# A change to a kernel

A Trainium2 kernel in Tile. Each change is traced through the code before it is run; then its result is given, and at the end why.

## The inputs

From the reference program:

~~~python
kernel_name = 'mk_gps_d2_gnn_r16_65ac3d'
~~~

The reference program's inputs, by name, type and shape:

~~~text
x: float32 [1250, 768]
src: int32 [21250]
dst: int32 [21250]
L0_gnn_W1: float32 [768, 768]
L0_gnn_a_src1: float32 [4, 192]
L0_gnn_a_dst1: float32 [4, 192]
L0_gnn_b1: float32 [768]
L0_gnn_W2: float32 [768, 768]
L0_gnn_a_src2: float32 [4, 192]
L0_gnn_a_dst2: float32 [4, 192]
L0_gnn_b2: float32 [768]
L0_mix_qkv_w: float32 [2304, 768]
L0_mix_qkv_b: float32 [2304]
L0_mix_proj_w: float32 [768, 768]
L0_mix_proj_b: float32 [768]
L0_mix_rf: float32 [256, 96]
L0_ffn_router_w: float32 [4, 768]
L0_ffn_router_b: float32 [4]
L0_ffn_w1: float32 [4, 768, 1536]
L0_ffn_b1: float32 [4, 1536]
L0_ffn_w2: float32 [4, 1536, 768]
L0_ffn_b2: float32 [4, 768]
L0_ffn_ln_g: float32 [768]
L0_ffn_ln_b: float32 [768]
L1_gnn_W1: float32 [768, 768]
L1_gnn_att_src1: float32 [768]
L1_gnn_att_dst1: float32 [768]
L1_gnn_b1: float32 [768]
L1_gnn_W2: float32 [768, 768]
L1_gnn_att_src2: float32 [768]
L1_gnn_att_dst2: float32 [768]
L1_gnn_b2: float32 [768]
L1_mix_Wq: float32 [768, 768]
L1_mix_bq: float32 [768]
L1_mix_Wk: float32 [768, 768]
L1_mix_bk: float32 [768]
L1_mix_Wv: float32 [768, 768]
L1_mix_bv: float32 [768]
L1_mix_Wo: float32 [768, 768]
L1_mix_bo: float32 [768]
L1_ffn_router_w: float32 [8, 768]
L1_ffn_w1: float32 [8, 128, 768]
L1_ffn_w2: float32 [8, 768, 128]
~~~

## The kernel

This version passes the check below. Parts that the changes do not touch are left out, as marked.

~~~python
import math
from contextlib import ExitStack
import concourse.bass as bass
import concourse.tile as tile
from concourse import mybir
from concourse.masks import make_identity
from concourse._compat import with_exitstack
F32 = mybir.dt.float32
F32R = mybir.dt.float32r
F16 = mybir.dt.float16
BF = mybir.dt.bfloat16
I32 = mybir.dt.int32
U16 = mybir.dt.uint16
AF = mybir.ActivationFunctionType
OP = mybir.AluOpType
AX = mybir.AxisListType
N = 1250
P = 125
T = 10
D = 768
KD = 6
HALF = D // 2
BANK = 512
WH = KD * HALF
CH = 2 * P
TGRP = [(0, 4), (4, 4), (8, 2)]
UGRP = [(0, 4), (4, 3), (7, 3)]
NCOLS = [(0, 418), (418, 416), (834, 416)]
SLOT = T * 772
CHUNKS = [(2 * i, 2) for i in range(5)]
NEG = -1.0e30
EPS = 1e-5
RS = -(1024 / 27) ** (1 / 7)
RSEED = 1597463007 - 2.0 ** 30 - 2.0 ** 22 * math.log2(-RS)
NE = 21250 // P
WIN = [(max(0, 17 * t - 2), min(NE, 17 * t + 19)) for t in range(T)]
def row(ap, parts, off, n):
    return bass.AP(tensor=ap.tensor, offset=ap.offset + off, ap=[[0, parts], [1, n]])
class Pair:
    def __init__(self, h, l):
        self.h, self.l = h, l
    def __getitem__(self, i):
        return Pair(self.h[i], self.l[i])
    def view(self, s, **k):
        return Pair(self.h.rearrange(s, **k), self.l.rearrange(s, **k))
def R(ap):
    return ap.bitcast(F32R)
def F(ap):
    return ap.bitcast(F32)
@with_exitstack
def kernel_body(ctx: ExitStack, tc: tile.TileContext, a, out: bass.AP):
    nc = tc.nc
    V, S, G, PE = nc.vector, nc.scalar, nc.gpsimd, nc.tensor
    uid = [0]
    def nm(s):
        uid[0] += 1
        return f"{s}_{uid[0]}"
    def pool(name, bufs=1, **k):
        return tc.tile_pool(name=nm(name), bufs=bufs, reuse_waits="tile", **k)
    def psum_pool():
        return pool("psum", 1, space=bass.MemoryType.PSUM)
    const = ctx.enter_context(pool("const"))
    big = ctx.enter_context(pool("big"))
    wpool = ctx.enter_context(pool("wpool", 2))
    rawp = ctx.enter_context(pool("rawp"))
    dram = ctx.enter_context(pool("dram", space=bass.MemoryType.DRAM))
    ident = const.tile([128, 128], F32, name="ident")
    make_identity(nc, ident)
    identp = ident[:P, :P]
    ones = const.tile([128, 128], F32, name="ones")
    V.memset(ones, 1.0)
    lower = const.tile([128, 8, 8], F32, name="lower")
    G.memset(lower, 1.0)
    G.affine_select(out=lower, in_=lower, compare_op=OP.is_gt, fill=0.0, base=0,
                    pattern=[[1, 8], [-1, 8]], channel_multiplier=0)
    identr = const.tile([8, 8], F32, name="identr")
    V.tensor_copy(R(identr), ident[:8, :8])
    def selrow(r, k):
        return R(identr)[:k, r:r + 1].to_broadcast([k, P])
    mask_d = dram.tile([2, T, P, N], BF, name="mask_d")
    cnt_d = dram.tile([2, P, T, N], U16, name="cnt_d")
    x_d = dram.tile([T, P, D], F32, name="x_d")
    x2_d = dram.tile([T, P, D], F32, name="x2_d")
    x_t = a["x"].rearrange("(t p) d -> t p d", p=P)
    psum = [None]
    def bank(tag):
        p, tags = psum[0]
        if isinstance(tags[tag], str):
            tag = tags[tag]
        return p.tile([128, BANK], F32, tag=tag, name=nm(tag), bufs=tags[tag])
    class psums:
        def __init__(self, **tags):
            self.tags = tags
        def __enter__(self):
            self.cm = psum_pool()
            self.old = psum[0]
            psum[0] = (self.cm.__enter__(), self.tags)
        def __exit__(self, *e):
            psum[0] = self.old
            return self.cm.__exit__(*e)
    def slot(tag, shape, name):
        n = 1
        for v in shape[1:]:
            n *= v
        t = big.tile([128, SLOT], F32, tag=tag, name=nm(name))
        v = t[:shape[0], :n]
        if len(shape) == 3:
            v = v.rearrange("p (a b) -> p a b", a=shape[1])
        elif len(shape) == 4:
            v = v.rearrange("p (a b c) -> p a b c", a=shape[1], b=shape[2])
        return v
    def half(tag, shape, name):
        n = 1
        for v in shape[1:]:
            n *= v
        t = big.tile([128, SLOT // 2], F32, tag=tag, name=nm(name))
        v = t[:shape[0], :n]
        if len(shape) == 3:
            return v.rearrange("p (a b) -> p a b", a=shape[1])
        return v.rearrange("p (a b c) -> p a b c", a=shape[1], b=shape[2])
    class XT:
        def __init__(self, halves):
            self.halves = halves
        def k(self, k):
            return self.halves[k // 3][:, k % 3]
    def xT_half(j, name):
        return Pair(*[R(half(f"B{j}{q}", [128, 3, N], name)) for q in range(2)])
    def xT_pair(name):
        return XT([xT_half(j, name) for j in range(2)])
    def mm3(o, steps, start=True, stop=True, **k):
        n = 3 * len(steps)
        i = 0
        for x, y in steps:
            for l, r in ((x.h, y.h), (x.h, y.l), (x.l, y.h)):
                PE.matmul(o, l, r, start=start and i == 0, stop=stop and i == n - 1, **k)
                i += 1
    def lowpart(o, x, h, eng):
        eng.tensor_sub(o, x, h)
    def raw_weight(src, rp=rawp, **k):
        w = rp.tile([128, WH], F32, tag="raw", name=nm("raw"), **k)
        n = src.shape[1] * src.shape[2]
        nc.sync.dma_start(w[:, :n].rearrange("p (a b) -> p a b", a=src.shape[1]), src)
        return w, n
    def split_weight(raw, n, low=(V, G), into=None):
        if into is None:
            w = wpool.tile([128, 2, WH], F32, tag="w", name=nm("w"))
            into = w[:, 0], w[:, 1]
        h, l = into
        for i, eng in enumerate(low):
            s = slice(i * n // 2, (i + 1) * n // 2)
            S.copy(R(h[:, s]), raw[:, s])
            lowpart(R(l[:, s]), raw[:, s], h[:, s], eng)
        return Pair(R(h[:, :n]), R(l[:, :n]))
    def colhalf(m, j):
        return m[:, j * HALF:(j + 1) * HALF].rearrange("(k p) n -> p k n", p=128)
    def weight(m, j, rp=rawp, **k):
        return split_weight(*raw_weight(colhalf(m, j), rp), **k).view("p (k n) -> p k n", k=KD)
    def transpose3(src, dst, n0, relu=False, tag="tr"):
        ps = bank(tag)
        for i in range(3):
            PE.transpose(ps[:, i * P:(i + 1) * P], src[:, i * 128:(i + 1) * 128], identp)
        o = dst[:, :, n0:n0 + P]
        v = ps[:, :3 * P].rearrange("p (i n) -> p i n", i=3)
        if relu:
            S.activation(o.h, v, AF.Relu)
            V.scalar_tensor_tensor(o.l, v, 0.0, F(o.h), op0=OP.max, op1=OP.subtract)
        else:
            S.copy(o.h, v)
            V.tensor_sub(o.l, v, F(o.h))
    def transpose_pair(src, dst, n0):
        for j in range(2):
            transpose3(src[:, j * HALF:(j + 1) * HALF], dst.halves[j], n0)
    def ln_stats(lp, tiles):
        rs = lp.tile([P, 2, len(tiles)], F32, tag="ln_rs", name=nm("ln_rs"), bufs=2)
        for i, x in enumerate(tiles):
            st = lp.tile([P, 2, 6], F32, tag="ln_st", name=nm("ln_st"), bufs=4)
            mv = lp.tile([P, 2], F32, tag="ln_mv", name=nm("ln_mv"), bufs=4)
            rr = lp.tile([P, 2], F32, tag="ln_rr", name=nm("ln_rr"), bufs=4)
# ... lines 179 to 182 left out
            V.tensor_scalar_add(ve, ve, EPS)
            V.tensor_scalar(r.bitcast(I32), ve.bitcast(I32), 1, None, op0=OP.logical_shift_right)
            V.tensor_scalar(r.bitcast(I32), r.bitcast(I32), -1.0, 1597463007.0, op0=OP.mult, op1=OP.add)
            for k in (3.0, 12.0, 768.0):
# ... lines 187 to 191 left out
    class Norm:
        def __init__(self, lp):
            self.lp = lp
            self.half = lp.tile([P, T, 2], F32, name=nm("ln_half"))
            self.nm, self.ve, self.r, self.w, self.b = [lp.tile([P, T], F32, name=nm("ln")) for _ in range(5)]
            self.junk = lp.tile([P, D], BF, name=nm("ln_junk"))
        def squares(self, x, t):
            V.tensor_scalar(self.nm[:, t:t + 1], self.half[:, t, 0:1], self.half[:, t, 1:2], -1.0 / D,
                            op0=OP.add, op1=OP.mult)
            S.activation(self.junk, x, AF.Square, bias=self.nm[:, t:t + 1], accum_out=self.ve[:, t:t + 1])
# ... lines 202 to 205 left out
            def square():
                if t1 == t0 + 1:
                    V.scalar_tensor_tensor(w, r, v, r, op0=OP.mult, op1=OP.mult)
                else:
                    V.tensor_mul(w, r, r)
                    V.tensor_mul(w, w, v)
# ... lines 212 to 217 left out
        def apply(self, o, x, t):
            S.activation(o, x, AF.Identity, bias=self.b[:, t:t + 1], scale=self.r[:, t:t + 1])
    def normalize(o, x, rs, i):
        S.activation(o, x, AF.Identity, bias=rs[:, 1, i:i + 1], scale=rs[:, 0, i:i + 1])
    def rows3(o, xT, n0, w, n=None):
        mm3(o, [(xT.k(k)[:, n0:n0 + P], w[:, k, :]) for k in range(KD)])
    def cols3(o, w, c0, m, xT, n0, n):
        mm3(o, [(w[:, k, c0:c0 + m], xT.k(k)[:, n0:n0 + n]) for k in range(KD)])
    def bias_row(r, b1, b2):
        nc.sync.dma_start(r[0], row(b1, P, 0, D))
        nc.sync.dma_start(r[1], row(b2, P, 0, D))
        G.tensor_add(r[0], r[0], r[1])
        return r[0]
    def project(mp, tag, ttag, bufs, att, wo, brow, src, put):
        for t in range(T):
            xin = mp.tile([P, D], F32, tag=tag, name=nm("xin"), bufs=bufs[0])
# ... lines 234 to 236 left out
            for j in range(2):
                at = mp.tile([128, 2, 3, P], F32, tag=ttag, name=nm("attT"), bufs=bufs[1])
# ... lines 239 to 246 left out
    def top2(rp, v, sel, parts, g, n):
        va = v.unsqueeze(2).to_broadcast([parts, g, n, n])
        vb = v.unsqueeze(3).to_broadcast([parts, g, n, n])
        gt = rp.tile([parts, g, n, n], F32, name=nm("gt"))
        eq = rp.tile([parts, g, n, n], F32, name=nm("eq"))
        rank = rp.tile([parts, g, n], F32, name=nm("rank"))
        V.tensor_tensor(gt, va, vb, op=OP.is_gt)
        V.tensor_tensor(eq, va, vb, op=OP.is_equal)
        V.tensor_mul(eq, eq, lower[:parts, :n, :n].unsqueeze(1).to_broadcast([parts, g, n, n]))
        V.tensor_add(gt, gt, eq)
        V.tensor_reduce(rank, gt, AX.X, OP.add)
        V.tensor_scalar(sel, rank, 1.5, None, op0=OP.is_lt)
    class Gat:
        def __init__(self, gs, H, names):
            self.H, self.C, self.gs = H, D // H, gs
            self.W, self.asd, self.add = [a[n] for n in names]
            self.mx = gs.tile([P, T, H], F32, name=nm("mx"))
            self.sdc = gs.tile([P, T, 2 * H], F32, name=nm("sdc"))
            self.s2 = gs.tile([P, T, H], F32, name=nm("s2"))
            self.s8 = gs.tile([P, T, H], F32, name=nm("s8"))
            self.ab = gs.tile([P, T, 2, H], F32, name=nm("ab"))
            self.wa = gs.tile([128, 2, KD, 2, max(1, H // 2)], F32, name=nm("wa"))
            self.wzt = gs.tile([128, 2, KD, 2 * H], F32, name=nm("wz"))
        def vectors(self, ga, ap, js=(0, 1), **ak):
# ... lines 271 to 273 left out
            for j in js:
                w, n = raw_weight(colhalf(self.W, j))
                w = w.rearrange("p (k h c) -> p k h c", k=KD, h=nh)
                arow = ap.tile([128, 2, HALF], F32, name=nm("arow"), **ak)
                for s, v in enumerate((self.asd, self.add)):
                    nc.sync.dma_start(arow[:, s, :], row(v, 128, j * HALF, HALF))
                av = arow.rearrange("p s (h c) -> p s h c", h=nh)
                for s in range(2):
                    for k in range(KD):
                        for h in range(nh):
                            junk = ga.tile([128, HALF], BF, tag="wjunk", name=nm("wjunk"), bufs=1)
# ... lines 285 to 299 left out
        def load(self, kw=({}, {})):
            self.ws = [weight(self.W, j, **k) for j, k in enumerate(kw)]
        def terms(self, gm, xT, x0, t0, nt, rows="bc", tmp=None):
            H = self.H
            n = nt * P
            m = n + n % 2
            ps = bank("mm")
            cols3(ps[:2 * H, :m], self.wz, 0, 2 * H, xT, x0, m)
            tp, tk = tmp or (gm, {"bufs": 1})
            sf, sh, sl = [tp.tile([P, m], F32, name=nm("sf"), **({"tag": f"sf{i}"} | tk))[:2 * H] for i in range(3)]
            S.copy(sf, ps[:2 * H, :m])
            V.tensor_copy(R(sh), sf)
            V.tensor_sub(R(sl), sf, sh)
            ps = bank("bc")
            for i in range(nt):
                PE.transpose(ps[:P, i * 2 * H:(i + 1) * 2 * H], sf[:, i * P:(i + 1) * P], ident[:2 * H, :2 * H])
            V.tensor_copy(self.sdc[:, t0:t0 + nt, :], ps[:P, :nt * 2 * H].rearrange("p (i h) -> p i h", i=nt))
            ss = self.sdc[:, t0:t0 + nt, :H]
            V.tensor_scalar_mul(self.s2[:, t0:t0 + nt], ss, 0.2)
            V.tensor_sub(self.s8[:, t0:t0 + nt], ss, self.s2[:, t0:t0 + nt])
            sr = gm.tile([P, H, n], F32, tag="srow", name=nm("srow"), bufs=1)
            for h in range(H):
                ps = bank(rows)
                for q, v in enumerate((sh, sl)):
                    PE.matmul(ps[:P, :m], selrow(h, 2 * H), R(v), start=(q == 0), stop=(q == 1))
                S.copy(sr[:, h, :], ps[:P, :n])
            return gm, sr, t0, n
        def maxes(self, gm, sr, t0, n, d0=0, d1=T):
            H = self.H
            for d in range(d0, d1):
                mk = gm.tile([P, n], BF, tag="mk", name=nm("mk"), bufs=2 if H > 1 else 4)
                nc.sync.dma_start(mk, mask_d[0, d, :, t0 * P:t0 * P + n])
                mt = gm.tile([P, H], F32, tag="mt", name=nm("mt"), bufs=3)
                for h in range(H):
                    junk = gm.tile([P, n], BF, tag="junk", name=nm("junk"), bufs=1)
                    o = self.mx[:, d, h:h + 1] if t0 == 0 else mt[:, h:h + 1]
                    V.tensor_tensor_reduce(junk, mk, sr[:, h, :], 1.0, -3.0e38, op0=OP.add, op1=OP.max, accum_out=o)
                if t0:
                    V.tensor_max(self.mx[:, d, :], self.mx[:, d, :], mt)
        def shifts(self, d0=0, d1=T):
            dv, mx, ab = self.sdc[:, d0:d1, self.H:], self.mx[:, d0:d1], self.ab[:, d0:d1]
            V.tensor_add(mx, mx, dv)
            V.scalar_tensor_tensor(mx, mx, 0.2, mx, op0=OP.mult, op1=OP.max)
            V.tensor_sub(ab[:, :, 0, :], dv, mx)
            V.scalar_tensor_tensor(ab[:, :, 1, :], dv, 0.2, mx, op0=OP.mult, op1=OP.subtract)
        def features(self, hh, xT, x0, t, js=(0, 1), tag="mm"):
            for j in js:
                ps = bank(tag)
                rows3(ps[:P, :HALF], xT, x0, self.ws[j])
                if self.H > 1:
                    S.copy(hh[j][:, t, :, :self.C], ps[:P, :HALF].rearrange("p (h c) -> p h c", c=self.C))
                else:
                    o = hh[j][:, t, :HALF]
                    S.copy(o.h, ps[:P, :HALF])
                    V.tensor_sub(o.l, ps[:P, :HALF], F(o.h))
        def aggregate(self, gw, cnt, hh, d0, nd, emit, rtag="bc"):
            H, C = self.H, self.C
            n = nd * P
            m = n + n % 2
            abT = gw.tile([2 * H, 2, m], F32, tag="abT", name=nm("abT"), bufs=1)
            if m > n:
                V.tensor_scalar_mul(R(abT[:, :, n:]), ones[:2 * H, :2].unsqueeze(2), 0.0)
            ps = bank(rtag)
            for i in range(nd):
                PE.transpose(ps[:2 * H, i * P:(i + 1) * P], self.ab[:, d0 + i].rearrange("p s h -> p (s h)"), identp)
            S.copy(R(abT[:, 0, :n]), ps[:2 * H, :n])
            V.tensor_sub(R(abT[:, 1, :n]), ps[:2 * H, :n], abT[:, 0, :n])
            for h in range(H):
                rows = [gw.tile([P, n], F32, tag="rows", name=nm("rows"), bufs=3) for _ in range(2)]
                for s in range(2):
                    ps = bank(rtag)
                    for q in range(2):
                        PE.matmul(ps[:P, :m], selrow(s * H + h, 2 * H), R(abT[:, q, :]),
                                  start=(q == 0), stop=(q == 1))
                    S.copy(rows[s], ps[:P, :n])
                dif = gw.tile([P, n], F32, tag="dif", name=nm("dif"), bufs=1)
                G.tensor_sub(dif, rows[0], rows[1])
                acc = [bank("acc") for _ in range((nd + 1) // 2 if H > 1 else 2 * nd)]
                for t in range(T):
                    e = gw.tile([P, n], F32, tag="e", name=nm("e"), bufs=5 if H > 1 else 4)
# ... lines 380 to 387 left out
                    if H > 1:
                        for i in range(nd):
                            PE.matmul(acc[i // 2][:P, (i % 2) * (C + 1):(i % 2 + 1) * (C + 1)],
                                      e[:, i * P:(i + 1) * P], hh[h // 2][:, t, h % 2, :], start=(t == 0 and i % 2 == 0),
                                      stop=(t == T - 1), skip_group_check=True)
                    else:
                        et = gw.tile([P, 2, n], F32, tag="ep", name=nm("ep"), bufs=3)
# ... lines 395 to 401 left out
                for i in range(nd):
                    r = gw.tile([P, 1], F32, tag="r", name=nm("r"), bufs=4)
# ... lines 404 to 410 left out
    MH, HD, RF = 8, 96, 256
    scale = HD ** -0.5
    class Features:
        def __init__(self, mp, mc):
            self.mp = mp
            rft = mc.tile([HD + 1, 2, RF], F32, name="rf")
            raw = mp.tile([HD + 1, RF], F32, name="rfraw", tag="fk", bufs=3)
# ... lines 418 to 422 left out
            nst = mc.tile([HD, HD + 1], F32, name="nsel")
            V.tensor_scalar_mul(R(nst[:, :HD]), ones[:HD, :HD], 0.0)
            V.tensor_scalar_mul(R(nst[:, HD:]), ones[:HD, :1], -0.5)
            self.nsel = R(nst)
        def chunk(self, w, b, n0):
            mp = self.mp
            kf = mp.tile([HD, 4, CH], F32, tag="kf", name=nm("kf"))
# ... lines 430 to 435 left out
            kp = mp.tile([128, WH], F32, tag="kp", name=nm("kp"))[:HD + 1, :8 * CH].rearrange(
# ... lines 437 to 440 left out
            for i in range(2):
                sp = mp.tile([HD, 2, 2, CH], F32, tag="sp", name=nm("sp"), bufs=1)
                V.tensor_copy(R(sp[:, 0]), kf[:, 2 * i:2 * i + 2])
                lowpart(R(sp[:, 1]), kf[:, 2 * i:2 * i + 2], sp[:, 0], G)
                pn = bank("pn")
                for q in range(2):
                    PE.matmul(pn[:HD + 1, :2 * CH], self.nsel, R(sp[:, q]).rearrange("p h n -> p (h n)"),
                              start=(q == 0), stop=(q == 1))
                pv = pn[HD:HD + 1, :2 * CH].rearrange("p (h n) -> p h n", h=2)
                o = kp[HD:HD + 1, :, 2 * i:2 * i + 2, :]
                S.copy(R(o[:, 0]), pv)
                V.tensor_sub(R(o[:, 1]), pv, o[:, 0])
            return Pair(R(kp[:, 0]), R(kp[:, 1]))
    xT0 = xT_pair("xT0")
    flag = const.tile([128, 2], I32, name="flag")
# ... lines 456 to 463 left out
    mixc = ExitStack()
    mc = mixc.enter_context(pool("mix0c"))
    kv = mc.tile([128, MH, 2, HD + 1], F32, name="kv")
    mixp = ExitStack()
# ... lines 468 to 470 left out
    idf = ep.tile([P, 2, NE], F32, name="idf")
    iota = ep.tile([P, N // 2], F16, name="iota")
    sc = ep.tile([P, 2, NE], F32, name="sc")
    x0 = slot("B2", [P, T, D], "x0")
    def edge_ids():
        ids = mp.tile([NE // 2, 2, 2, P], I32, tag="fk", name="ids", bufs=3)
        for q, s in enumerate(("src", "dst")):
            nc.sync.dma_start(ids[:, q], a[s].rearrange("(g r p) -> r g p", g=2, p=P))
        lim = mp.tile([P, 2, NE], F32, tag="fk", name="lim", bufs=3)
# ... lines 480 to 483 left out
        idr = mp.tile([NE // 2, 2, 2, P], F32, tag="fk", name="idr", bufs=3)
        V.tensor_copy(idr, ids)
        ps = bank("pe")
        for q in range(2):
            for g in range(2):
                PE.transpose(ps[:P, (2 * q + g) * 85:(2 * q + g + 1) * 85], idr[:, q, g, :], ident[:85, :85])
        V.tensor_copy(idf, ps[:P, :2 * NE].rearrange("p (q c) -> p q c", q=2))
        V.tensor_tensor(lim[:, 0], idf[:, 1], lim[:, 0], op=OP.is_lt)
        V.tensor_tensor(lim[:, 1], idf[:, 1], lim[:, 1], op=OP.is_gt)
        flagf = mc.tile([128, 1], F32, name="flagf")
# ... lines 494 to 502 left out
    def edges_done(t, ct, mk, cu, cnt_o, mask_o):
        dg = ct[:, t * P:(t + 1) * P]
        V.tensor_add(dg, dg, identp)
        V.tensor_scalar(mk, ct, 0.0, NEG, op0=OP.is_equal, op1=OP.mult)
        nc.sync.dma_start(mask_o, mk)
        for t0, nt in TGRP:
            ps = bank("pe")
            for i in range(nt):
                PE.transpose(ps[:P, i * P:(i + 1) * P], ct[:, (t0 + i) * P:(t0 + i + 1) * P], identp)
            V.tensor_copy(cu[:, t0:t0 + nt, :], ps[:P, :nt * P].rearrange("p (i d) -> p i d", i=nt))
        nc.sync.dma_start(cnt_o, cu)
    def normalize0(t0, nt):
        xs = [x0[:, t, :] for t in range(t0, t0 + nt)]
        rs = ln_stats(mc, xs)
        for i, xt in enumerate(xs):
            normalize(xt, xt, rs, i)
            transpose_pair(xt, xT0, (t0 + i) * P)
    with psums(mm=6, pe=2, tr="mm"):
# ... lines 521 to 526 left out
        with tc.If(unsorted > 0):
            for t in range(T):
                ct = mp.tile([P, N], F32, tag="kp", name=nm("ct"))
                V.memset(ct, 0.0)
                with tc.For_i(0, NE, 1) as c:
                    hs = mp.tile([P, N], BF, tag="kf", name=nm("hs"))
# ... lines 533 to 535 left out
                    hd = mp.tile([P, P], BF, tag="fk", name=nm("hd"), bufs=3)
                    V.tensor_scalar(hd, iota[:, :P], idf[:, 1, bass.ds(c, 1)], -1.0 * P * t,
                                    op0=OP.subtract, op1=OP.is_equal)
                    for n0, n in NCOLS:
                        ps = bank("mm")
                        PE.matmul(ps[:P, :n], hd, hs[:, n0:n0 + n], start=True, stop=True)
                        V.tensor_add(ct[:, n0:n0 + n], ct[:, n0:n0 + n], ps[:P, :n])
                mk = mp.tile([P, N], BF, tag="kf", name=nm("mk"))
                cu = mp.tile([P, T, P], U16, tag="sp", name=nm("cu"), bufs=1)
                edges_done(t, ct, mk, cu, cnt_d[0, :, :, t * P:(t + 1) * P], mask_d[0, t])
    side = nc.values_load(flag[0:1, 1:2], engines=[mybir.EngineType.SP], min_val=0, max_val=1)
    with psums(mm=2, pn=1, pk=1, acc=2, pe=2, tr="acc"):
# ... lines 548 to 550 left out
        eb = big.tile([128, 2 * SLOT], BF, tag="B2", name="eb")[:P]
# ... lines 552 to 555 left out
        ctb = [ep.tile([P, N], F32, name=nm("ct"))]
        def edge_tile(t):
            pa = [bank("pe") for _ in range(2)]
            c0, c1 = WIN[t]
            for c in range(c0, c1):
# ... lines 561 to 566 left out
                V.tensor_scalar(hd, iota[:, :P], idf[:, 1, c:c + 1], -1.0 * P * t, op0=OP.subtract, op1=OP.is_equal)
                for i, (n0, n) in enumerate(((0, 313), (313, 312))):
                    PE.matmul(pa[i][:P, :n], hd, hots[c][:, n0:n0 + n], start=(c == c0), stop=(c == c1 - 1))
            ct = ctb[0]
            for i, (n0, n) in enumerate(((0, 313), (313, 312))):
                hi = ct[:, 625 + n0:625 + n0 + n]
                V.tensor_scalar(hi, pa[i][:P, :n], 1.0 / 4096, -0.32, op0=OP.mult, op1=OP.add)
                V.tensor_scalar(hi, hi, 12582912.0, 12582912.0, op0=OP.add, op1=OP.subtract)
                V.scalar_tensor_tensor(ct[:, n0:n0 + n], hi, -4096.0, pa[i][:P, :n], op0=OP.mult, op1=OP.add)
            edges_done(t, ct, mkb[t % 2], cub[t % 2], cnt_d[bass.ds(side, 1), :, :, t * P:(t + 1) * P].rearrange("o p t d -> (o p) t d"),
                       mask_d[bass.ds(side, 1), t].rearrange("o p s -> (o p) s"))
        ft = Features(mp, mc)
        kb = mc.tile([128, 6], F32, name="kb")
        nc.sync.dma_start(kb, a["kbT"])
        V.tensor_scalar_mul(kb, kb, scale)
        vb = mc.tile([P, D], F32, tag="vrow", name="vb")
        nc.sync.dma_start(vb, row(a["vb"], P, 0, D))
        for j in range(2):
# ... lines 585 to 587 left out
            for c in range(T // 2):
                edge_tile(5 * j + c)
                va = mp.tile([P, 2, 4, HD + 1], F32, tag="va", name=nm("va"), bufs=3)
# ... lines 591 to 597 left out
                for h in range(4):
# ... lines 599 to 601 left out
                    fk = mp.tile([P, 2, RF], F32, tag="fk", name=nm("fk"), bufs=3)
                    S.activation(fk, pk[:P, :2 * RF].rearrange("p (i m) -> p i m", i=2), AF.Exp)
                    for i in range(2):
                        for m in range(2):
                            o = ((h % 2) * 2 + m) * (HD + 1)
                            PE.matmul(acc[h // 2][:, o:o + HD + 1], fk[:, i, m * 128:(m + 1) * 128],
                                      va[:, i, h, :], start=(c == 0 and i == 0 and h % 2 == 0 and m == 0),
                                      stop=(c == 4 and i == 1), skip_group_check=True)
            for b in range(2):
                S.copy(kv[:, 4 * j + 2 * b:4 * j + 2 * b + 2], acc[b][:, :4 * (HD + 1)].rearrange(
                    "p (h m d) -> p h m d", h=2, m=2))
    edges.close()
    att = slot("B2", [P, T, D], "att0")
    with pool("gv0") as ga, psums(mm=3, pn=1, pk=1, po=2, bc=1, tr="po"):
        qb = mc.tile([128, 6], F32, name="qb")
        nc.sync.dma_start(qb, a["qbT"])
        V.tensor_scalar_mul(qb, qb, scale)
        brow = bias_row([p.tile([P, D], F32, tag=g, name=nm("brow")) for p, g in ((mc, "vrow"), (mp, "kf"))],
                        a["proj_b"], a["g0_b2"])
        for j in range(2):
            wq = weight(a["wqT"], j)
            (g1, g2)[j].vectors(ga, mp, tag="va", bufs=3)
            for c in range(T // 2):
                qp = ft.chunk(wq, qb[:, 3 * j:3 * j + 3], c * CH)
                po = [bank("po") for _ in range(2)]
                for h in range(4):
# ... lines 628 to 630 left out
                    fq = mp.tile([128, 2, CH], F32, tag="fk", name=nm("fq"), bufs=3)
                    S.activation(fq, pq[:, :2 * CH].rearrange("p (m n) -> p m n", m=2), AF.Exp)
                    for i in range(2):
                        for m in range(2):
                            PE.matmul(po[i][:P, h * (HD + 1):(h + 1) * (HD + 1)], fq[:, m, i * P:(i + 1) * P],
                                      kv[:, 4 * j + h, m, :], start=(h == 0 and m == 0), stop=(m == 1),
                                      skip_group_check=True)
                for i in range(2):
                    pv = po[i][:P, :4 * (HD + 1)].rearrange("p (h d) -> p h d", h=4)
                    den = mp.tile([P, 4], F32, tag="den", name=nm("den"))
                    V.tensor_scalar_max(den, pv[:, :, HD], 1e-6)
                    V.reciprocal(den, den)
                    V.tensor_mul(att[:, 2 * c + i, j * HALF:(j + 1) * HALF].rearrange("p (h d) -> p h d", h=4),
                                 pv[:, :, :HD], den.unsqueeze(2).to_broadcast([P, 4, HD]))
                if j == 1:
                    g1.maxes(*g1.terms(ga, xT0, c * CH, 2 * c, 2))
        wo = [weight(a["projT"], j) for j in range(2)]
        project(mp, "kf", "va", (2, 3), att, wo, brow, x_t, lambda t, xt: nc.sync.dma_start(x_d[t], xt))
        g1.load(({"into": [mp.tile([128, WH], F32, tag="kp", name=nm("w1")) for _ in range(2)]}, {}))
# ... lines 650 to 655 left out
    mixp.close()
    mixc.close()
    with ExitStack() as blk:
        cp = blk.enter_context(pool("cnt0"))
        cnt = cp.tile([P, T, N], U16, name="cnt0")
        nc.sync.dma_start(cnt, cnt_d[0])
        hh2 = [half(f"B1{j}", [P, T, 2, C0 + 1], "hh2") for j in range(2)]
        for j in range(2):
            G.memset(hh2[j][:, :, :, C0:], 1.0)
        ot = [half(f"B0{j}", [128, 2, 3, 4 * P], "oT0") for j in range(2)]
        gw0 = blk.enter_context(pool("gl1"))
        with pool("gl1w", 2) as gw, psums(acc=4, mm=2, tr=1, bc=1):
            b1row = gw.tile([P, D], F32, name="b1row", bufs=1)
# ... lines 669 to 671 left out
            o1 = rawp.tile([128, WH], F32, tag="raw", name="o1")[:P, :4 * HALF].rearrange("p (i c) -> p i c", i=4)
            oT = XT([Pair(R(ot[j][:, 0]), R(ot[j][:, 1])) for j in range(2)])
            for t0, nt in UGRP:
                def relu0(i, h, po, r):
                    c = (h % 2) * C0
                    V.scalar_tensor_tensor(o1[:, i, c:c + C0], po[0], r, b1row[:, h * C0:(h + 1) * C0],
                                           op0=OP.mult, op1=OP.add)
                    if h % 2:
                        transpose3(o1[:, i], oT.halves[h // 2], i * P, relu=True, tag="acc" if h == H0 - 1 else "tr")
                g1.aggregate(gw, [cnt[:, t, t0 * P:(t0 + nt) * P] for t in range(T)], hh1, t0, nt, relu0)
                if t0:
                    g2.maxes(*due)
                due = g2.terms(gw0, oT, 0, t0, nt, rows="acc", tmp=(gw, {"tag": "e", "bufs": 5}))
                if t0 + nt == T:
                    g2.maxes(*due, d1=TGRP[0][1])
# ... lines 687 to 691 left out
        with pool("gl2w", 2) as gw, psums(acc=4, mm=2, bc=2, tr="bc"):
            pl = rawp.tile([128, WH], F32, tag="raw", name="pl")[:, :D]
            pooled = []
            for t0, nt in TGRP:
# ... lines 696 to 699 left out
                for t in range(t0, t0 + nt):
                    xt = gw.tile([P, D], F32, tag="xt", name=nm("xt")) if t0 + nt == T else y[:, t, :]
                    nc.sync.dma_start(xt, x_d[t])
                    xs.append(xt)
                def add0(i, h, po, r):
                    ys = xs[i][:, h * C0:(h + 1) * C0]
                    V.scalar_tensor_tensor(ys, po[0], r, ys, op0=OP.mult, op1=OP.add)
                g2.aggregate(gw, [cnt[:, t, t0 * P:(t0 + nt) * P] for t in range(T)], hh2, t0, nt, add0)
                rs = ln_stats(gw, xs)
                for i, xt in enumerate(xs):
                    t = t0 + i
                    nc.sync.dma_start(x2_d[t], xt)
                    normalize(y[:, t, :], xt, rs, i)
                    for j in range(2):
                        if t == 0:
                            pooled.append(bank("mm"))
                        PE.matmul(pooled[j][:, :HALF], ones[:P, :], y[:, t, j * HALF:(j + 1) * HALF],
                                  start=(t == 0), stop=(t == T - 1))
                if t0:
                    for t in range(t0 - TGRP[0][1], t0):
                        transpose3(y[:, t, :HALF], xT1.halves[0], t * P)
            for j in range(2):
                S.copy(pl[:, j * HALF:(j + 1) * HALF], pooled[j][:, :HALF])
    NEXP, FB = 4, 12
    xT1.halves.append(xT_half(1, "xT1"))
    with psums(mm=3, o=3, tr=2):
        fctx = ExitStack()
        fc = fctx.enter_context(pool("f0c"))
        gate = fc.tile([128, NEXP], F32, name="gate")
        co = const.tile([128, 4, 2], F32, name="co")
        idx = fc.tile([128, 2], F32, name="idx")
        idxi = fc.tile([128, 2], I32, name="idxi")
# ... lines 732 to 734 left out
        with pool("rt0") as rp:
            rw = rp.tile([128, NEXP, D], F32, name="rw")
            nc.sync.dma_start(rw, bass.AP(tensor=a["f0_rw"].tensor, offset=a["f0_rw"].offset,
                                          ap=[[0, 128], [D, NEXP], [1, D]]))
            rb = rp.tile([128, NEXP], F32, name="rb")
            nc.sync.dma_start(rb, row(a["f0_rb"], 128, 0, NEXP))
            lg = rp.tile([128, 1, NEXP], F32, name="lg")
            l2 = rp.tile([128, NEXP], F32, name="l2")
            junk = rp.tile([128, D], F32, name="junk")
            for e in range(NEXP):
                V.tensor_tensor_reduce(junk, pl, rw[:, e], 1.0, 0.0, op0=OP.mult, op1=OP.add,
                                       accum_out=l2[:, e:e + 1])
            V.scalar_tensor_tensor(lg[:, 0], l2, 1.0 / N, rb, op0=OP.mult, op1=OP.add)
            sel = rp.tile([128, 1, NEXP], F32, name="sel")
            top2(rp, lg, sel, 128, 1, NEXP)
            m1 = rp.tile([128, 2], F32, name="m1")
            V.tensor_reduce(m1[:, 0:1], lg[:, 0, :], AX.X, OP.max)
            V.tensor_scalar(lg[:, 0, :], lg[:, 0, :], m1[:, 0:1], None, op0=OP.subtract)
            S.activation(gate, lg[:, 0, :], AF.Exp)
            V.tensor_mul(gate, gate, sel[:, 0, :])
            V.tensor_reduce(m1[:, 1:2], gate, AX.X, OP.add)
            V.reciprocal(m1[:, 1:2], m1[:, 1:2])
            V.tensor_scalar(gate, gate, m1[:, 1:2], None, op0=OP.mult)
            num = rp.tile([128, NEXP], F32, name="num")
            G.iota(num, pattern=[[1, NEXP]], base=0, channel_multiplier=0, allow_small_or_imprecise_dtypes=True)
            q = rp.tile([128, 2, NEXP], F32, name="q")
            V.scalar_tensor_tensor(q[:, 0], num, -4.0, sel[:, 0, :], op0=OP.add, op1=OP.mult)
# ... lines 762 to 767 left out
            hot = rp.tile([128, 2, NEXP], F32, name="hot")
            for s in range(2):
                V.tensor_scalar(hot[:, s], num, idx[:, s:s + 1], None, op0=OP.is_equal)
                V.tensor_mul(q[:, s], hot[:, s], gate)
            V.tensor_reduce(co[:, 0], q, AX.X, OP.add)
# ... lines 773 to 777 left out
        with pool("ff0", 2) as fp, pool("ff0h") as fh:
            parts = []
            for _ in range(2):
                w = wpool.tile([128, 2 * WH], F32, tag="w", name=nm("w"))
                parts += [w[:, i * 4 * HALF:(i + 1) * 4 * HALF] for i in range(3)]
            turn = [0]
            def expert_weight(src):
                w = rawp.tile([128, WH], F32, tag="raw", name=nm("raw"))[:, :4 * HALF]
                nc.sync.dma_start(w.rearrange("p (a b) -> p a b", a=src.shape[1]), src)
                i = turn[0] % 3
                turn[0] += 1
                return split_weight(w, 4 * HALF, low=(G, G), into=parts[2 * i:2 * i + 2]).view(
                    "p (a b) -> p a b", a=src.shape[1])
            def hidden(s, g):
                e = experts[s]
                w1 = expert_weight(a["f0_w1"][bass.ds(e, 1), :, g * 256:(g + 1) * 256].rearrange(
                    "e (k p) n -> p (e k) n", p=128))
                z = fp.tile([128, 2, N], F32, tag="z", name=nm("z"))
                for f in range(2):
                    for n0, n in NCOLS:
                        ps = bank("mm")
                        cols3(ps[:, :n], w1, f * 128, 128, xT1, n0, n)
                        V.tensor_scalar(z[:, f, n0:n0 + n], ps[:, :n], b1s[s][:, 2 * g + f:2 * g + f + 1], None,
                                        op0=OP.add)
                return z
            def activations(s, z, hf=None):
                u, h = [fp.tile([128, 2, N], F32, tag=q, name=nm(q), bufs=1) for q in "uh"]
                hf = hf or [fh.tile([128, 2, N], F32, tag=f"hf{q}", name=nm("hf")) for q in range(2)]
                for f in range(2):
                    G.tensor_scalar_min(u[:, f], z[:, f], 30.0)
                S.activation(u, u, AF.Exp)
                S.activation(h, u, AF.Ln, bias=ones[:, 0:1], scale=co[:, 2, s:s + 1])
                for f in range(2):
                    V.tensor_add(u[:, f], h[:, f], z[:, f])
# ... lines 812 to 818 left out
            def second(s, g, h, after=None):
# ... lines 820 to 822 left out
                if g == 2:
                    bs = fc.tile([P, D], F32, tag="bs", name=nm("bs"))
                    nc.sync.dma_start(bs, a["f0_b2"][bass.ds(e, 1), :].to_broadcast([P, D]))
                    G.tensor_scalar(bs, bs, co[:P, 0, s:s + 1], None, op0=OP.mult)
                    for t in range(T):
                        G.tensor_add(y[:, t, :], y[:, t, :], bs)
# ... lines 829 to 841 left out
            for s in range(2):
                b1s.append(fp.tile([128, FB], F32, name=nm("b1s")))
# ... lines 844 to 853 left out
        m1ctx = ExitStack()
        mc = m1ctx.enter_context(pool("mix1c"))
        mp = m1ctx.enter_context(pool("mix1", 2))
        g1, g2 = late
        gb = [mc.tile([P, D], F32, tag=f"row{i}", name=nm("ln_gb")) for i in range(2)]
        nc.sync.dma_start(gb[1], row(a["f0_b"], P, 0, D))
        nc.sync.dma_start(gb[0], row(a["f0_g"], P, 0, D))
        n2, n3 = Norm(mc), Norm(mc)
        xT2 = XT([xT_half(0, "xT2")])
        xin = []
        def load_in(t):
            xin.append(mp.tile([P, D], F32, tag="row", name=nm("xin"), bufs=6))
            nc.sync.dma_start(xin[t], x2_d[t])
            G.tensor_add(xin[t], xin[t], gb[1])
        def norm2(t):
            n2.squares(y[:, t, :], t)
            if t < 2:
                n2.chain(t, t + 1)
                norm3(t, 1)
            elif t % 2:
                n2.chain(t - 1, t + 1)
                if t < 6:
                    norm3(t)
        def norm3(t, n=2):
            for i in range(t - n + 1, t + 1):
                yt = y[:, i, :]
                if n == 1:
                    V.scalar_tensor_tensor(yt, yt, n2.nm[:, i:i + 1], gb[0], op0=OP.add, op1=OP.mult)
                else:
                    n2.apply(yt, yt, i)
                    G.tensor_mul(yt, yt, gb[0])
                for j in range(2):
                    c = slice(j * HALF, (j + 1) * HALF)
                    V.scalar_tensor_tensor(xin[i][:, c], yt[:, c], n2.r[:, i:i + 1] if n == 1 else 1.0, xin[i][:, c],
                                           op0=OP.mult, op1=OP.add, accum_out=n3.half[:, i, j:j + 1])
                nc.sync.dma_start(x_d[i], xin[i])
                n3.squares(xin[i], i)
            n3.chain(t - n + 1, t + 1)
# ... lines 892 to 895 left out
    LH, LD = 12, 64
    with psums(mm=4, acc=1, tr=2, bc=1, po="tr"):
        w0 = weight(a["Wk"], 0), weight(a["Wv"], 0)
        def norm_done(t):
            for i in (t - 1, t):
                n3.apply(y[:, i, :], xin[i], i)
                transpose_pair(y[:, i, :], xT2, i * P)
            if t + 5 < T:
                load_in(t + 5)
                load_in(t + 6)
                norm3(t + 6)
        kvb = mc.tile([128, LH // 2, 2, LD + 1], F32, name="kvb")
        G.memset(kvb, 0.0)
        kb = mc.tile([P, 2, D], F32, name="kb1")
        nc.sync.dma_start(kb[:, 0, :], row(a["bk"], P, 0, D))
        nc.sync.dma_start(kb[:, 1, :], row(a["bv"], P, 0, D))
        qb = mc.tile([128, KD], F32, name="qb1")
        nc.sync.dma_start(qb, a["bqT"])
        for j in range(2):
# ... lines 915 to 917 left out
            for t in range(T):
                if j == 0 and t % 2 == 0:
                    norm_done(t + 1)
                kt = mp.tile([P, HALF], F32, tag="qt", name=nm("kt"), bufs=6)
                ke = mp.tile([P, HALF], F32, tag="qt", name=nm("ke"), bufs=6)
                vt = mp.tile([P, 6, LD + 1], F32, tag="qt", name=nm("vt"), bufs=6)
# ... lines 924 to 934 left out
                for q in range(3):
                    PE.matmul(acc[:, q * 130:(q + 1) * 130], kt[:, q * 128:(q + 1) * 128], vt[:, 2 * q:2 * q + 2, :],
                              start=(t == 0 and q == 0), stop=(t == T - 1), skip_group_check=True)
                if j == 1 and t % 2:
                    g1.maxes(*g1.terms(mp, xT2, (t - 1) * P, t - 1, 2))
            for q in range(3):
                pv = acc[:, q * 130:(q + 1) * 130].rearrange("p (i d) -> p i d", i=2)
                S.copy(kvb[:LD, 3 * j + q, 0, :], pv[:LD, 0, :])
                S.copy(kvb[LD:, 3 * j + q, 1, :], pv[LD:, 1, :])
        att = slot("B2", [P, T, D], "att1")
        brow = bias_row([mc.tile([P, D], F32, tag=f"row{i}", name=nm("brow")) for i in range(2)], a["bo"], a["g1_b2"])
        for j in range(2):
            wq = weight(a["Wq"], j)
            for t0, nt in TGRP:
                n0, n = t0 * P, nt * P
                qs = []
                for q in range(3):
# ... lines 952 to 954 left out
                    qe = mp.tile([128, n], F32, tag="qe", name=nm("qe"))
                    qt = mp.tile([128, n], F32, tag="qt", name=nm("qt"), bufs=6)
# ... lines 957 to 961 left out
                for i in range(nt):
                    po = bank("po")
                    for q in range(3):
                        PE.matmul(po[:P, q * 130:(q + 1) * 130], qs[q][:, i * P:(i + 1) * P], kvb[:, 3 * j + q],
                                  start=(q == 0), stop=True, skip_group_check=True)
                    pv = po[:P, :390].rearrange("p (h d) -> p h d", d=LD + 1)
                    den = mp.tile([P, 6], F32, tag="den", name=nm("den"))
                    V.reciprocal(den, pv[:, :, LD])
                    V.tensor_mul(att[:, t0 + i, j * HALF:(j + 1) * HALF].rearrange("p (h d) -> p h d", d=LD),
                                 pv[:, :, :LD], den.unsqueeze(2).to_broadcast([P, 6, LD]))
        wo = [weight(a["Wo"], j) for j in range(2)]
        project(mp, "row", "row", (6, 6), att, wo, brow, x_d, lambda t, xt: nc.sync.dma_start(x2_d[t], xt))
# ... lines 974 to 976 left out
    def cnt_chunk(gw, t0, nt):
        if gw is rawp:
            c = rawp.tile([128, WH], F32, tag="raw", name=nm("cnt"))[:P, :T * nt * P // 2].bitcast(U16).rearrange(
                "p (t n) -> p t n", t=T)
            nc.sync.dma_start(c, cnt_d[0, :, :, t0 * P:(t0 + nt) * P])
            return [c[:, t] for t in range(T)]
        cs = []
        for i in (0, T // 2):
            c = gw.tile([P, T // 2, nt * P], U16, tag="cnt", name=nm("cnt"), bufs=3)
            nc.sync.dma_start(c, cnt_d[0, :, i:i + T // 2, t0 * P:(t0 + nt) * P])
            cs += [c[:, t] for t in range(T // 2)]
        return cs
    def ones_column(p):
        V.tensor_copy(p.h[:, :, HALF:], ones[:P, :2 * T].rearrange("p (t q) -> p t q", t=T))
        V.tensor_scalar_mul(p.l[:, :, HALF:], ones[:P, :2 * T].rearrange("p (t q) -> p t q", t=T), 0.0)
    with psums(acc=4, mm=1, tr=2, bc=1):
        gm = gctx.enter_context(pool("gm1"))
        with pool("hh1") as hp:
            hl = R(hp.tile([P, T, D + 2], F32, name="hh1l"))
            hv = R(slot("B2", [P, T, D + 2], "hh1h"))
            hh1 = [Pair(hv[:, :, :HALF], hl[:, :, :HALF]), Pair(hv[:, :, HALF:], hl[:, :, HALF:])]
            ones_column(hh1[1])
            g3 = ExitStack()
            gw0 = g3.enter_context(pool("gl3"))
            b1row = gw0.tile([P, D], F32, name="b1row1")
            ot0 = gw0.tile([128, 2, 3, 2 * P], F32, tag="oT", name="oT0")
# ... lines 1003 to 1007 left out
            with pool("gl3w", 2) as gw:
# ... lines 1009 to 1011 left out
                for t0, nt in CHUNKS:
                    ot = [gw0.tile([128, 2, 3, nt * P], F32, tag="oT", name=nm("oT")) if t0 else ot0,
                          rawp.tile([128, WH], F32, tag="raw", name=nm("oTr"))[:, :6 * nt * P].rearrange(
                              "p (q k n) -> p q k n", q=2, k=3)]
                    oT = XT([Pair(R(v[:, 0]), R(v[:, 1])) for v in ot])
                    def relu1(i, h, po, r):
                        for q in range(2):
                            o1 = gw.tile([P, HALF], F32, tag="ep", name=nm("o1"), bufs=3)
                            V.scalar_tensor_tensor(o1, po[q], r, b1row[:, q * HALF:(q + 1) * HALF],
                                                   op0=OP.mult, op1=OP.add)
                            transpose3(o1, oT.halves[q], i * P, relu=True)
                    g1.aggregate(gw, cnt_chunk(gw, t0, nt), hh1, t0, nt, relu1, "tr")
                    due = g2.terms(gm, oT, 0, t0, nt, tmp=(gw0, {"bufs": 1}))
                    g2.maxes(*due, d1=T if t0 + nt < T else CHUNKS[0][1])
                    for i in range(nt):
# ... lines 1027 to 1029 left out
        xn = gctx.enter_context(pool("ln4")).tile([P, T, D], F32, name="xn4")
        with pool("gl4w", 2) as gw:
            g2.shifts(d1=CHUNKS[0][1])
            for t0, nt in CHUNKS:
                for t in range(t0, t0 + nt):
                    nc.sync.dma_start(x[:, t, :], x2_d[t])
                def add1(i, h, po, r):
                    for q in range(2):
                        xs = x[:, t0 + i, q * HALF:(q + 1) * HALF]
                        V.scalar_tensor_tensor(xs, po[q], r, xs, op0=OP.mult, op1=OP.add)
                if t0 == CHUNKS[1][0]:
                    g2.maxes(*due, d0=t0)
                    g2.shifts(d0=t0)
                g2.aggregate(gw, cnt_chunk(gw if t0 else rawp, t0, nt), hh2, t0, nt, add1, "tr")
                rs = ln_stats(gw, [x[:, t, :] for t in range(t0, t0 + nt)])
                for i in range(nt):
                    normalize(xn[:, t0 + i, :], x[:, t0 + i, :], rs, i)
    NX = 8
    xT3 = xT_pair("xT3")
    with pool("f1c") as fc, psums(mm=3, o=3, tr=2):
        for t in range(T):
            transpose_pair(xn[:, t, :], xT3, t * P)
        gate = fc.tile([P, T, NX], F32, name="gate1")
        with pool("rt1") as rp:
            rw = rp.tile([128, 2, KD, NX], F32, name="rw1")
            raw = rp.tile([128, KD, NX], F32, name="rw1raw")
# ... lines 1056 to 1059 left out
            pr = rp.tile([P, T, NX], F32, name="probs")
            lt = rp.tile([NX, N], F32, name="lt")
            pl = bank("tr")
            for t0, nt in TGRP:
                n0, n = t0 * P, nt * P
                ps = bank("mm")
                cols3(ps[:NX, :n], rwp, 0, NX, xT3, n0, n)
                S.copy(lt[:, n0:n0 + n], ps[:NX, :n])
                for t in range(t0, t0 + nt):
                    PE.transpose(pl[:P, t * NX:(t + 1) * NX], lt[:, t * P:(t + 1) * P], ident[:NX, :NX])
            V.tensor_copy(pr, pl[:P, :T * NX].rearrange("p (t e) -> p t e", t=T))
            sm = rp.tile([P, T], F32, name="sm")
            smb = sm.unsqueeze(2).to_broadcast([P, T, NX])
            V.tensor_reduce(sm, pr, AX.X, OP.max)
            V.tensor_sub(pr, pr, smb)
# ... lines 1075 to 1079 left out
            for t in range(T):
                PE.matmul(ps[:P, :NX], ones[:P, :P], pr[:, t, :], start=(t == 0), stop=(t == T - 1))
            run = rp.tile([P, NX], F32, name="run")
            V.tensor_scalar(run, ps[:P, :NX], -1.0, 1.0 - 0.9, op0=OP.add, op1=OP.mult)
            V.tensor_scalar(run, run, 1.0, 0.01, op0=OP.add, op1=OP.add)
            V.reciprocal(run, run)
            sel = rp.tile([P, T, NX], F32, name="sel1")
            top2(rp, pr, sel, P, T, NX)
            V.tensor_mul(pr, pr, run.unsqueeze(1).to_broadcast([P, T, NX]))
            V.tensor_mul(pr, pr, sel)
            V.tensor_reduce(sm, pr, AX.X, OP.add)
            V.reciprocal(sm, sm)
            V.tensor_mul(gate, pr, smb)
        with pool("ff1", 2) as fp:
            for e0 in range(0, NX, 3):
# ... lines 1095 to 1099 left out
                for f in range(ne):
                    e = e0 + f
                    h = fp.tile([128, N], F32, tag="h", name=nm("h"), bufs=1)
                    hf = fp.tile([128, 2, N], F32, tag="hf", name=nm("hf"))
# ... lines 1104 to 1124 left out
    def c(v):
        return np.ascontiguousarray(np.asarray(v))
# ... lines 1127 to 1155 left out
def kernel(**inputs):
# ... lines 1157 to 1163 left out
    for name, v in _layout(inputs).items():
        arrays[f"in_{name}_dram"] = v
        args[name] = nc.dram_tensor(f"in_{name}_dram", v.shape, _mybir.dt.from_np(v.dtype), kind="ExternalInput").ap()
    out = nc.dram_tensor("out_0_dram", (N, D), _mybir.dt.from_np(_np.dtype("float32")), kind="ExternalOutput").ap()
# ... lines 1168 to 1172 left out
~~~

## The check

Each version is built for the chip and then run in the instruction-level simulator with its race detector on. The run must end, and the outputs must be finite and agree with the reference within bounds. A version can fail by a data race, a semaphore race, a deadlock, NaN or inf, wrong values, a read of memory that it has not written, or a refusal by the build. The simulator fills memory that was never written with NaN and refuses most reads of bytes that still belong to an earlier tile. Tile gives a tile its slot at its first write; tiles of one tag take their slots in the order in which the code first writes them, while other ready work may be reordered; a deadlock over slots is found when the kernel is built.

## Change 1, to the kernel above

~~~diff
--- before.py
+++ after.py
@@ -73,10 +73,11 @@
     G.memset(lower, 1.0)
     G.affine_select(out=lower, in_=lower, compare_op=OP.is_gt, fill=0.0, base=0,
                     pattern=[[1, 8], [-1, 8]], channel_multiplier=0)
-    identr = const.tile([8, 8], F32, name="identr")
-    V.tensor_copy(R(identr), ident[:8, :8])
-    def selrow(r, k):
-        return R(identr)[:k, r:r + 1].to_broadcast([k, P])
+    identr = const.tile([64, 8], F32, name="identr")
+    for q in (0, 32):
+        V.tensor_copy(R(identr[q:q + 8]), ident[q:q + 8, q:q + 8])
+    def selrow(r, k, q=0):
+        return R(identr)[q:q + k, r:r + 1].to_broadcast([k, P])
     mask_d = dram.tile([2, T, P, N], BF, name="mask_d")
     cnt_d = dram.tile([2, P, T, N], U16, name="cnt_d")
     x_d = dram.tile([T, P, D], F32, name="x_d")
@@ -306,7 +307,8 @@
             ps = bank("mm")
             cols3(ps[:2 * H, :m], self.wz, 0, 2 * H, xT, x0, m)
             tp, tk = tmp or (gm, {"bufs": 1})
-            sf, sh, sl = [tp.tile([P, m], F32, name=nm("sf"), **({"tag": f"sf{i}"} | tk))[:2 * H] for i in range(3)]
+            sf, sp = [tp.tile([P, m], F32, name=nm("sf"), **({"tag": f"sf{i}"} | tk)) for i in range(2)]
+            sf, sh, sl = sf[:2 * H], sp[:2 * H], sp[32:32 + 2 * H]
             S.copy(sf, ps[:2 * H, :m])
             V.tensor_copy(R(sh), sf)
             V.tensor_sub(R(sl), sf, sh)
@@ -321,7 +323,7 @@
             for h in range(H):
                 ps = bank(rows)
                 for q, v in enumerate((sh, sl)):
-                    PE.matmul(ps[:P, :m], selrow(h, 2 * H), R(v), start=(q == 0), stop=(q == 1))
+                    PE.matmul(ps[:P, :m], selrow(h, 2 * H, 32 * q), R(v), start=(q == 0), stop=(q == 1))
                 S.copy(sr[:, h, :], ps[:P, :n])
             return gm, sr, t0, n
         def maxes(self, gm, sr, t0, n, d0=0, d1=T):
@@ -356,20 +358,22 @@
             H, C = self.H, self.C
             n = nd * P
             m = n + n % 2
-            abT = gw.tile([2 * H, 2, m], F32, tag="abT", name=nm("abT"), bufs=1)
+            abt = gw.tile([64, m], F32, tag="abT", name=nm("abT"), bufs=1)
+            abT = [abt[q:q + 2 * H] for q in (0, 32)]
             if m > n:
-                V.tensor_scalar_mul(R(abT[:, :, n:]), ones[:2 * H, :2].unsqueeze(2), 0.0)
+                for v in abT:
+                    V.tensor_scalar_mul(R(v[:, n:]), ones[:2 * H, :1], 0.0)
             ps = bank(rtag)
             for i in range(nd):
                 PE.transpose(ps[:2 * H, i * P:(i + 1) * P], self.ab[:, d0 + i].rearrange("p s h -> p (s h)"), identp)
-            S.copy(R(abT[:, 0, :n]), ps[:2 * H, :n])
-            V.tensor_sub(R(abT[:, 1, :n]), ps[:2 * H, :n], abT[:, 0, :n])
+            S.copy(R(abT[0][:, :n]), ps[:2 * H, :n])
+            V.tensor_sub(R(abT[1][:, :n]), ps[:2 * H, :n], abT[0][:, :n])
             for h in range(H):
                 rows = [gw.tile([P, n], F32, tag="rows", name=nm("rows"), bufs=3) for _ in range(2)]
                 for s in range(2):
                     ps = bank(rtag)
                     for q in range(2):
-                        PE.matmul(ps[:P, :m], selrow(s * H + h, 2 * H), R(abT[:, q, :]),
+                        PE.matmul(ps[:P, :m], selrow(s * H + h, 2 * H, 32 * q), R(abT[q]),
                                   start=(q == 0), stop=(q == 1))
                     S.copy(rows[s], ps[:P, :n])
                 dif = gw.tile([P, n], F32, tag="dif", name=nm("dif"), bufs=1)
~~~

### Trace

1. The diff, hunk by hunk.
- Hunk 1: `identr` grows from [8, 8] to [64, 8]; two VectorE copies fill partitions 0-7 and 32-39; `selrow` gains a partition offset `q`.
- Hunk 2, `terms`: three tiles become two; `sh` is `sp[:2 * H]`, `sl` is `sp[32:32 + 2 * H]`; tags `sf0`, `sf1`, or `e` through `tmp`.
- Hunk 3: the selector matmul into `bank(rows)` takes `selrow(h, 2 * H, 32 * q)`.
- Hunk 4, `aggregate`: tag `abT` goes from [2H, 2, m] to [64, m]; high part at partition 0, low part at 32; pad fill split in two; the matmul into `bank(rtag)` takes `selrow(s * H + h, 2 * H, 32 * q)` and `R(abT[q])`.

2. Is every byte of `identr` that is read written first? For q = 32 the copy reads `ident[32:40, 32:40]`, an 8 by 8 identity, into `identr[32:40]`; input and output both start at partition 32. `selrow` reads `[q:q + k, r:r + 1]` with k = 2H. The construction of the layer 0 `g1`, `g2` and `H0` is left out; `hh[h // 2]` and the earlier [8, 8] tile bound 2H at 8. Reads stay in partitions 0-7 and 32-39; 8-31 and 40-63 are never touched.

3. Is every byte of `sh` and `sl` written before the matmul? `V.tensor_copy(R(sh), sf)` and `V.tensor_sub(R(sl), sf, sh)` cover all m columns. The tile has P = 125 partitions, so 32 + 8 = 40 fits. First call: `g1.terms(ga, xT0, c * CH, 2 * c, 2)`, n = m = 250. With UGRP: (0, 4) gives m = 500, (4, 3) and (7, 3) give n = 375, m = 376. `sf` is copied over `:m`, so the pad column is carried into both parts as before.

4. Is the subtraction legal with its output at partition 32? Both SBUF inputs, `sf` and `sh`, start at partition 0. The Trainium skill, "VectorE: DVE Perf Modes", states that the refusal and the hang concern two SBUF inputs that start apart; a change of output quadrant appears there as a cause for holding the instruction. The inputs agree here. Input `sh` and output `sl` share a tile but lie on disjoint partitions, 0-7 against 32-39, so no element is overwritten while read. In `aggregate`, `V.tensor_sub(R(abT[1][:, :n]), ps[:2 * H, :n], abT[0][:, :n])` has one PSUM input and one SBUF input, both at partition 0. The pad fill is a single-input op from `ones[:2 * H, :1]`, shape [2H, 1], onto `v[:, n:]`, which is one column when m = n + 1.

5. Is `abT` fully written? For nd = 4: n = m = 500, both parts written over `:n`. For nd = 3: column 375 is zeroed at partitions 0 and 32, columns 0-374 come from the copy and the subtraction. For nd = 2: m = 250, no pad. The matmul reads `R(abT[q])`, 2H partitions by m columns, all covered.

6. Slots and space. Tag `e` with `bufs` 5 takes two tiles per `terms` call instead of three; tag `sf2` disappears; `abT` falls from 2·500·4 = 4000 to 2000 bytes per partition. `identr` keeps 32 bytes per partition. Fewer tiles are live at each point, and the release of `sp` follows the same matmuls that released `sh` and `sl`, so no new slot cycle forms.

7. Do the matmul operands agree in start partition? For q = 0 the stationary operand is `identr[0:2H]` and the moving one `sh` at partition 0. For q = 1 they are `identr[32:32 + 2H]` and `sl` at partition 32. The Trainium skill, "TensorE: Matmul & The Clock Gate", states that the row position of the tile follows the start partition of the two operands, at 0, 32, 64 or 96. Both pairs are consistent. The arithmetic in sequence is row h of `sh` plus row h of `sl`, the same sum as before.

8. Are the two matmuls of one group ordered? The lines:
`ps = bank(rows)`
`PE.matmul(ps[:P, :m], selrow(h, 2 * H, 32 * q), R(v), start=(q == 0), stop=(q == 1))`
Before the change both ran with K = 2H ≤ 8 at row position 0. Now q = 0 runs in row group 0 and q = 1 in row group 1. Both write `ps[:125, :m]`: the same bank, all four quadrants, the same 250 columns on the first call. The page cited in step 7 says small-K matmuls in different row groups run concurrently, a few nanoseconds apart; program order of start and end does not keep their writes from overlapping. The Trainium skill, "PSUM — Partial Sum Buffer", states that different row tiles may not access one bank at the same time, that software must synchronise them, and that such a pair was measured to raise the collision error at four or more fp32 columns.

9. Does anything stand between them? Both operands of q = 1 can be ready before q = 0 issues. On h = 0, the second matmul needs `sl` from `V.tensor_sub`, and the first needs only `sh`; the wait on VectorE says nothing about completion of the first matmul. From h = 1 on, in the H > 1 layers, all inputs are long complete and the pair issues back to back. Tile gives two TensorE instructions on one bank queue order only, which is insufficient across row tiles; its safe form is one PSUM tile per row tile, and here one `bank(rows)` tile serves both. The loop holds no manual dependency, drain or instruction of another engine between q = 0 and q = 1. The pair is an unordered write and accumulate on one bank.

10. `aggregate` repeats the pattern: for each h and s, `ps = bank(rtag)` takes `R(abT[0])` at partition 0 and `R(abT[1])` at partition 32 into `ps[:P, :m]`, m = 500, 376 or 250. Successive groups on `bc=1` are separated by `S.copy(rows[s], ps[:P, :n])` and the slot release, so only the pair within a group conflicts.

11. Weighing. Coverage, shapes, slots and space close in steps 2 to 6. The conflict of steps 8 and 9 is structural: every selector pair has it, first in `g1.terms` during the j == 1 pass of the `gv0` block, then in every `aggregate`. A refusal at build would come earlier, either for the quadrant shift on VectorE or for the row-tile pair, but no printed line or stated rule establishes one, and Tile's description leaves the row-tile case to the author. A simulator executing the pair in sequence would compute right values, so a pass depends on the detector ignoring row tiles. The forecast is a PSUM bank conflict reported as a data race at the first selector pair in `terms`.

Verdict before the run: it fails with a data race (chance of passing: 24 in 100).

### Result

The version failed with a data race.

~~~text
PsumBankConflict: PSUM bank conflict (core 0): PE WRITE(bc_720_5069) and the earlier PE WRITE(bc_720_5069) both use PSUM bank 7, partitions 0-31, and nothing orders them: the earlier instruction is PE instruction #2903 and engine PE is only synchronized with PE instructions through #2893. PSUM collision: two Tensor Engine matmuls from different row tiles (stationary operands at SBUF partitions 0 and 32, tiling mode 32x128) write the same PSUM bank quadrant (partitions 0-124 and 0-124) without ordering. The PE array runs different row tiles of one tiling mode concurrently; on trn2 this is NRT error 1004 (PSUM_COLLISION) at 4 or more fp32 columns per matmul and silently wrong sums at 1-2 columns.
Prior Instruction I-5070 :  PE Matmult wait:S[DVE_49]>=1085 out=[dt.float32@bc_720_5069_set:[[512, 125], [1, 250]]] in=[dt.float32r@sf_717_5058_set:[[250, 8], [1, 250]], dt.float32r@identr_79_set:[[8, 8], [0, 125]]] start_tensor_calc=True stop_tensor_calc=False tile_size=(32, 128) tile_position=(0, 0) 
Current Instruction I-5071 :  PE Matmult out=[dt.float32@bc_720_5069_set:[[512, 125], [1, 250]]] in=[dt.float32r@sf_717_5058_set+8000:[[250, 8], [1, 250]], dt.float32r@identr_79_set+256:[[8, 8], [0, 125]]] start_tensor_calc=False stop_tensor_calc=True tile_size=(32, 128) tile_position=(32, 0)  update:S[PE_49]+=3
~~~

## Trying a fix

Steps 8 and 9 found this fault. `bc_720_5069` is the one `bank(rows)` tile: I-5070 reads `sf_717_5058_set` at row position 0, I-5071 at +8000 (32 rows of 250), position 32. Each part needs its own PSUM tile here and at step 10's `bank(rtag)`.

~~~diff
--- before.py
+++ after.py
@@ -322,8 +322,11 @@
             sr = gm.tile([P, H, n], F32, tag="srow", name=nm("srow"), bufs=1)
             for h in range(H):
-                ps = bank(rows)
                 for q, v in enumerate((sh, sl)):
-                    PE.matmul(ps[:P, :m], selrow(h, 2 * H, 32 * q), R(v), start=(q == 0), stop=(q == 1))
-                S.copy(sr[:, h, :], ps[:P, :n])
+                    ps = bank(rows)
+                    PE.matmul(ps[:P, :m], selrow(h, 2 * H, 32 * q), R(v), start=True, stop=True)
+                    if q:
+                        V.tensor_add(sr[:, h, :], sr[:, h, :], ps[:P, :n])
+                    else:
+                        S.copy(sr[:, h, :], ps[:P, :n])
             return gm, sr, t0, n
         def maxes(self, gm, sr, t0, n, d0=0, d1=T):
@@ -372,9 +375,12 @@
                 rows = [gw.tile([P, n], F32, tag="rows", name=nm("rows"), bufs=3) for _ in range(2)]
                 for s in range(2):
-                    ps = bank(rtag)
                     for q in range(2):
+                        ps = bank(rtag)
                         PE.matmul(ps[:P, :m], selrow(s * H + h, 2 * H, 32 * q), R(abT[q]),
-                                  start=(q == 0), stop=(q == 1))
-                    S.copy(rows[s], ps[:P, :n])
+                                  start=True, stop=True)
+                        if q:
+                            V.tensor_add(rows[s], rows[s], ps[:P, :n])
+                        else:
+                            S.copy(rows[s], ps[:P, :n])
                 dif = gw.tile([P, n], F32, tag="dif", name=nm("dif"), bufs=1)
                 G.tensor_sub(dif, rows[0], rows[1])
~~~

Two live tiles never share a bank, and with `bc=1` the low matmul waits for the `S.copy` that read the high one, so no bank takes unordered writes from two row tiles. `V.tensor_add` has one PSUM input and forms the same fp32 sum. No tag gains a slot, and each wait points back to an earlier reader, so no slot cycle is expected. The remaining risk is a later fault that the first conflict hid. Chance of passing: 88 in 100.

The patched version passed the check.

The run confirms that one PSUM tile per row tile ends the conflict and keeps the outputs within bounds; the patched version was not run on a chip. It cures the fault and keeps the parts at partitions 0 and 32. It gives up accumulating the pair in PSUM, adds a VectorE add, and lets no pair overlap where its tiles come from a tag with one slot, such as `bc=1`. The `aggregate` hunk was changed in the same run, so no run proves it alone.

## Why change 1 failed

The deciding rule stands in the message and in the Trainium skill, "PSUM — Partial Sum Buffer": two row tiles must not access one bank quadrant at once, and software has to order them. Before the change `sh`, `sl` and `selrow` all started at partition 0, one row tile, where queue order suffices. A chip would be harmed: that page reports error 1004 at four or more fp32 columns.

The trace in hindsight. Steps 8 and 9 decided it, and the run bore them out. One clause of step 9 is false: at h = 0 the first matmul does not need `sh` alone. With `bc=1` in the `gv0` block it also needs the bank that `V.tensor_copy(self.sdc[:, t0:t0 + nt, :], ...)` reads, a VectorE copy written after the subtraction that makes `sl`. The names place the reported pair at h = 0 (`sf_717`, then a `bc` tile, `srow` and `bc_720`), and the message shows the VectorE wait on I-5070 and none on I-5071. The conclusion of step 9 stands. Step 2 inferred the bound 2H ≤ 8 with the construction of `g1` left out; the 8 partitions of both operands agree with it for this call. The result settles the doubts of step 11: the build accepted both the output at partition 32 and the row-tile pair, and the detector does track row tiles. The pair in `aggregate`, step 10, was not reached in the failing run, and the patched version mends it together with the first.

To carry over. When a change moves a matmul's operands to another start partition (0, 32, 64, 96), compare the row tile of every matmul that writes the same PSUM bank: the TensorE queue does not order writes from two row tiles of one tiling mode into one bank and quadrant, whether or not they belong to one accumulation group. Give each row tile its own PSUM tile, or order the writes by a wait.
